# A change to a kernel

A Trainium2 kernel in raw Bass. Each change is traced through the code before it is run; then its result is given, and at the end why.

## The inputs

From the reference program:

~~~python
kernel_name = 'mk_gnn_resnorm_d4_gnn_r32_4e3367'
~~~

The reference program's inputs, by name, type and shape:

~~~text
x: float32 [3125, 128]
src: int32 [103125]
dst: int32 [103125]
edge_attr_32: float32 [103125, 32]
edge_type_50: int32 [103125]
L0_gnn_W: float32 [128, 128]
L0_gnn_att_src: float32 [4, 32]
L0_gnn_att_dst: float32 [4, 32]
L0_gnn_bias: float32 [128]
L0_gnn_bn_gamma: float32 [128]
L0_gnn_bn_beta: float32 [128]
L0_gnn_ln_gamma: float32 [128]
L0_gnn_ln_beta: float32 [128]
L0_gnn_res_W: float32 [128, 128]
L0_gnn_res_b: float32 [128]
L0_gnn_bnres_gamma: float32 [128]
L0_gnn_bnres_beta: float32 [128]
L1_gnn_W: float32 [128, 128]
L1_gnn_b: float32 [128]
L1_gnn_gamma: float32 [128]
L1_gnn_beta: float32 [128]
L2_gnn_bases: float32 [4, 128, 128]
L2_gnn_comps: float32 [50, 4]
L2_gnn_alpha: float32 [50, 1]
L3_gnn_W1: float32 [160, 256]
L3_gnn_b1: float32 [256]
L3_gnn_g1: float32 [256]
L3_gnn_be1: float32 [256]
L3_gnn_W2: float32 [256, 128]
L3_gnn_b2: float32 [128]
L3_gnn_Wu: float32 [256, 128]
L3_gnn_bu: float32 [128]
L3_gnn_gu: float32 [128]
L3_gnn_beu: float32 [128]
~~~

## The kernel

This version passes the check below. Parts that the changes do not touch are left out, as marked.

~~~python
from contextlib import ExitStack
import concourse.bass as bass
from concourse import mybir
F32 = mybir.dt.float32
BF16 = mybir.dt.bfloat16
F16 = mybir.dt.float16
I32 = mybir.dt.int32
ALU = mybir.AluOpType
ACT = mybir.ActivationFunctionType
AX_X = mybir.AxisListType.X
ENG = mybir.EngineType
P = 128
N, E, D = 3125, 103125, 128
HEADS, HC = 4, 32
EDIM, HID = 32, 256
REL, BASES = 50, 4
NT = -(-N // P)
LAST = N - (NT - 1) * P
NPAD = NT * P
PAD_NODE = NPAD - 1
ET = -(-E // P)
SLOTS = ET + NT - 1
SG = -(-SLOTS // P)
SPAD = SG * P
RING = 10
HALF = RING // 2
ITER = SLOTS // RING
# ... lines 28 to 30 left out
EDGE_AHEAD, COPY_AHEAD, SQUARES_AHEAD = 16, 15, 10
INV_STEPS = 12
MS = 5
COLS0 = D + 2 * HEADS + 1
COLS3 = HID + 1
NACC = 5
TRASH = NPAD
ACC_ROWS = NPAD + P
BIG = 1e30
EPS = 1e-5
STAGES = ["slots_made", "rows_made", "base_max", "att_made", "base_scale", "a_zeros", "edge_values", "slot_max_made", "carries_made",
          "max_made", "ex_argument", "loop_argument", "l0_attention_out", "x1_made", "h1_made",
          "zeros_made", "l1_ready", "scatter_rows_made", "l2_scaled", "l2_y_parts", "l2_coef_tail", "x3_made",
          "l3_w1_centered", "p_made", "l3_ready", "u_normed", "out_made"]
STAGE = {name: n + 1 for n, name in enumerate(STAGES)}
VECS = ["att_src", "att_dst", "bias", "bn_g", "bn_b", "ln_g", "ln_b", "res_b", "bnres_g", "bnres_b",
        "b_l1", "g_l1", "be_l1", "bu", "gu", "beu"]
def gnn_stack(nc, x, src_t, dst_t, typ_t, attr_t, W0, resW, vec, W1T, bases, comps, alpha, W1x, W1e, b1, g1, be1,
              W2, b2, Wu, out, layers=4):
    with ExitStack() as ctx:
        def sb(name, shape, dt=F32):
            return ctx.enter_context(nc.sbuf_tensor(name, shape, dt))
        def sem(name):
            return ctx.enter_context(nc.semaphore(name))
        events = {}
        def ev(name):
            if name not in events:
                events[name] = sem(name)
            return events[name]
        h_dram = nc.dram_tensor("h_dram", (NPAD, D), F32, kind="Internal").ap()
        as_dram = nc.dram_tensor("as_dram", (NPAD, HEADS), F32, kind="Internal").ap()
        p_dram = nc.dram_tensor("p_dram", (NPAD, HID), F32, kind="Internal").ap()
        slot_dram = [nc.dram_tensor(f"slot_dram{k}", (SPAD, 1), I32, kind="Internal").ap() for k in range(2)]
        acc_dram = [nc.dram_tensor(f"acc_dram{k}", (ACC_ROWS, D), F32, kind="Internal").ap() for k in range(NACC)]
        X = sb("X", [P, NT, D])
        H = sb("H", [P, NT, D])
        ACCB = sb("ACCB", [P, NT * COLS3])
# ... lines 68 to 74 left out
        ARENA = sb("ARENA", [P, SPAD * 21])
        def carve(buf, at, *dims):
            n = 1
            for d in dims:
                n *= d
            names = "abcd"[:len(dims)]
            return buf[:, at:at + n].rearrange("p (" + " ".join(names) + ") -> p " + " ".join(names),
                                               **dict(zip(names[1:], dims[1:])))
        AS = carve(ARENA, 0, SPAD, 4)
        ADAS = carve(ARENA, SPAD * 4, SPAD, 8)
        EXF = carve(ARENA, SPAD * 12, SPAD, 9)
        DR, SR, TR, DL, HI, LO, VALID, FIRST, SPARE = [carve(ARENA, SPAD * (12 + k), SG, P) for k in range(9)]
        RI = T12[:, 0:3 * SPAD].bitcast(I32).rearrange("p (k g l) -> p k g l", k=3, l=P)
        HII = T12[:, 3 * SPAD:4 * SPAD].bitcast(I32).rearrange("p (g l) -> p g l", l=P)
        HIC, LOC = ACCB[:, 0:SPAD], ACCB[:, SPAD:2 * SPAD]
        OHA = carve(ACCB[:, 2 * SPAD:2 * SPAD + RING * 64].bitcast(BF16), 0, 2, HALF, P)
        LOA = carve(ACCB[:, 2 * SPAD + RING * 64:2 * SPAD + RING * 128].bitcast(BF16), 0, 2, HALF, P)
        HIA = carve(ACCB[:, 2 * SPAD + RING * 128:2 * SPAD + RING * 141].bitcast(BF16), 0, 2, HALF, 26)
        OTA = carve(ACCB, 2 * SPAD + RING * 141, 2, HALF, P)
        VT, AT = carve(T12, 0, SG, HEADS, P), carve(T12, SPAD * 4, SG, HEADS, P)
        FT = carve(ACCB, 0, SG, HEADS, P)
        MT = carve(ACCB, 0, SPAD, HEADS)
        FIRSTC = T12[:, SPAD * 4:SPAD * 5]
        R_FM, R_LM, R_FD, R_LD, R_LINK, R_W = [ARENA[0:HEADS, SPAD * (12 + k):SPAD * (13 + k)] for k in (1, 2, 3, 4, 5, 8)]
        R_CF, R_CB, R_A = [ACCB[0:HEADS, SPAD * (4 + k):SPAD * (5 + k)] for k in range(3)]
        R_OUT = R_LD
        MSG0 = carve(ARENA, 0, MS, COLS0)
        COEF = carve(ARENA, 0, SPAD, BASES)
        YP = [carve(ARENA[:, o:o + NT * 2 * D].bitcast(F16), 0, NT, BASES * D)
              for o in (SPAD * 4, SPAD * 4 + NT * 2 * D)]
        l1r = SPAD * 4
        OHT = carve(ARENA[:, l1r:l1r + RING * 64].bitcast(BF16), 0, 2, HALF, P)
        OTT = carve(ARENA, l1r + RING * 64, 2, HALF, P)
        JUNK = carve(ARENA, l1r + RING * 192, 2, P)
        DUP = carve(ARENA, SPAD * 8, SPAD)
        FIRSTSRC = carve(ARENA, SPAD * 9, SPAD)
        l2r = SPAD * 4 + NT * BASES * D
        OH2 = carve(ARENA[:, l2r:l2r + P].bitcast(F16), 0, 2, P)
        OT2 = carve(ARENA[:, l2r + P:l2r + 2 * P].bitcast(F16), 0, 2, P)
        EQ = carve(ARENA, l2r + 4 * P, 2, P)
        MSG2 = carve(ARENA, l2r + 6 * P, 2, P)
        SRCH = ARENA[:, l2r + 8 * P:l2r + 8 * P + SPAD // 2].bitcast(F16)
        assert l2r + 8 * P + SPAD // 2 <= SPAD * 20
        PN = carve(ARENA, 0, NT, HID)
        l3r = NT * HID
        HC3 = carve(ARENA, l3r, RING3, HID)
        ZB = carve(ARENA, l3r + 2 * RING * HID, MS, HID)
        GE = carve(ARENA, l3r + 2 * RING * HID + MS * HID, MS, COLS3)
        A3 = carve(ARENA, l3r + 3 * RING * HID + MS * HID, RING, P)
        SQ = carve(ARENA, l3r + 4 * RING * HID, 2, HID)
        DLC = sb("DLC", [P, SPAD])
        SRC = sb("SRC", [P, SPAD])
        SRCI = sb("SRCI", [P, SPAD], I32)
        TYC = sb("TYC", [P, SPAD])
        SCI = ARENA[:, SPAD * 20:SPAD * 21].bitcast(I32)
        ttab = sb("ttab", [1, 2, SPAD], I32)
        iota = sb("iota", [P, P])
        iotab = sb("iotab", [P, P], BF16)
# ... lines 133 to 136 left out
        identh = sb("identh", [P, P], F16)
        tri = sb("tri", [P, P])
        ones = sb("ones", [P, P])
        VEC = sb("VEC", [P, len(VECS), D])
        B1 = sb("B1", [P, HID])
# ... lines 142 to 147 left out
        W1Ts = sb("W1Ts", [P, D])
        bas = sb("bas", [P, BASES, D])
        coef = sb("coef", [REL, BASES + 1])
        W1xs = sb("W1xs", [P, HID])
        W1es = sb("W1es", [EDIM, HID])
        W2s = sb("W2s", [P, 2, D])
        W2T = carve(ARENA, SPAD * 20, 2, D)
        W2U = carve(ARENA, SPAD * 20 + 2 * D, 2, D)
        Wus = sb("Wus", [P, 2, D])
        ADN = sb("ADN", [P, NT, 8])
        SMN = sb("SMN", [P, 4, NT, 4])
        DIS = sb("DIS", [P, 2, NT])
        HAS = sb("HAS", [P, NT])
# ... lines 161 to 169 left out
        SS = sb("SS", [P, 4, RING3])
        istage = sb("istage", [P, 2, HALF], I32)
        GR = sb("GR", [P, RING, D])
        OH = sb("OH", [P, MS, P])
        WIDE = ctx.enter_context(nc.psum_tensor("WIDE", [P, 7 * 512], F32))
        LASTB = ctx.enter_context(nc.psum_tensor("LASTB", [P, 512], F32))
        def bank(b, n=512):
            return LASTB[:, 0:n] if b == 7 else WIDE[:, b * 512:b * 512 + n]
        NODES = WIDE[:, 0:NT * D].rearrange("p (t f) -> p t f", f=D)
        def V(name):
            return VEC[:, VECS.index(name), :]
        def over_tiles(v):
            return v.unsqueeze(1).broadcast_to([P, NT, v.shape[-1]])
        def over_features(v, n=D):
            return v.unsqueeze(2).broadcast_to([P, v.shape[1], n])
# ... lines 185 to 187 left out
        stage_done = sem("stage_done")
# ... lines 189 to 191 left out
        WLOADS = 14 + len(VECS)
        class Chain:
            def __init__(self, eng, s):
                self.eng, self.s, self.n = eng, s, 0
            def __call__(self, ins):
                ins.then_inc(self.s, 1)
                self.n += 1
                self.eng.wait_ge(self.s, self.n)
        ctx.enter_context(nc.allow_non_contiguous_dma(reason="columns of the slot tables, once"))
        block = ctx.enter_context(nc.Block())
        def steps3(engine, body):
            with engine.Fori(0, ITER3) as i:
                for q in range(RING3):
                    body(i, q)
            for q in range(SLOTS - ITER3 * RING3):
                body(ITER3, q)
        def exists(i, q):
            return not isinstance(i, int) or i * RING3 + q < SLOTS
        def fills3(i, q):
            return i * (RING3 // RING) + (q // RING + 1)
        def tile_registers(engine, i, ahead=0, step=RING):
            return nc.values_load_multi_w_load_instructions(
                ttab[0:1, 1, bass.ds(i * step + ahead, RING)], engines=[engine], min_val=0, max_val=NT - 1,
                skip_runtime_bounds_check_because="the slot table is clamped to the node tiles when it is made")[1]
        @block.sync
        def _(sp):
            def store_nodes(table, tile):
                return sp.dma_start(table.rearrange("(t p) f -> p t f", p=P), tile)
            sp.dma_start(jendi[0:1, 0, :], dst_t[:, P - 1:P].rearrange("t a -> a t")).then_inc(ev("ends_loaded"), 16)
            sp.wait_ge(ev("x_padding_zero"), 1)
            sp.dma_start(X[:, 0:NT - 1, :], x[0:(NT - 1) * P, :].rearrange("(t p) f -> p t f", p=P)).then_inc(ev("x_loaded"), 16)
            sp.dma_start(X[0:LAST, NT - 1, :], x[(NT - 1) * P:N, :]).then_inc(ev("x_loaded"), 16)
            w = [(W0s[:, :], W0), (resWs[:, :], resW), (W1Ts[:, :], W1T),
                 (bas[:, :, :], bases.rearrange("b d f -> d b f")),
                 (coef[:, 0:BASES], comps), (coef[:, BASES:BASES + 1], alpha),
                 (W1xs[:, :], W1x), (W1es[:, :], W1e),
                 (W2s[:, :, :], W2.rearrange("(k p) f -> p k f", p=P)),
                 (Wus[:, :, :], Wu.rearrange("(k p) f -> p k f", p=P)),
                 (B1[:, :], b1.partition_broadcast(P)), (G1[:, :], g1.partition_broadcast(P)),
# ... lines 231 to 233 left out
            for dst, s in w:
                sp.dma_start(dst, s).then_inc(weights_loaded, 16)
            sp.wait_ge(stage_done, STAGE["slots_made"])
            for k in range(2):
                sp.dma_start(slot_dram[k].rearrange("(g p) a -> p (g a)", p=P), sloti[:, k, :]).then_inc(ev("slots_stored"), 16)
            sp.wait_ge(ev("slots_stored"), 32)
            for k in range(2):
                sp.dma_start(ttab[0:1, k, :], slot_dram[k].rearrange("s a -> a s")).then_inc(ev("slots_loaded"), 16)
            sp.wait_ge(stage_done, STAGE["att_made"])
            store_nodes(as_dram, ADN[:, :, 4:8]).then_inc(ev("as_stored"), 16)
            store_nodes(h_dram, H[:, :, :]).then_inc(ev("h0_stored"), 16)
            if layers > 1:
                sp.wait_ge(stage_done, STAGE["h1_made"])
                store_nodes(h_dram, H[:, :, :]).then_inc(ev("h1_stored"), 16)
            if layers > 2:
                sp.wait_ge(stage_done, STAGE["zeros_made"])
                for k in range(NACC):
                    sp.dma_start(acc_dram[k].rearrange("(t p) f -> p t f", p=P),
                                 carve(T12, 0, NT + 1, D)).then_inc(ev("acc_zero_stored"), 16)
                sp.wait_ge(ev("scatters_done"), 1)
                for k, dst in enumerate([T1, T2, ACC1, ACC1B, H[:, :, :]]):
                    sp.dma_start(dst, acc_dram[k][0:NPAD, :].rearrange("(t p) f -> p t f", p=P)).then_inc(ev("acc_loaded"), 16)
            if layers > 3:
                sp.wait_ge(stage_done, STAGE["p_made"])
                store_nodes(p_dram, PN).then_inc(ev("p_stored"), 16)
                with sp.Fori(0, ITER) as i:
                    tiles = nc.values_load_multi_w_load_instructions(
                        ttab[0:1, 0, bass.ds(i * RING, RING)], engines=[ENG.SP], min_val=0, max_val=ET - 1,
                        skip_runtime_bounds_check_because="the slot table is clamped to the edge tiles when it is made")[1]
                    for q in range(RING):
                        sp.wait_ge(ev("l3_edge_part"), i * RING + q + 1)
                        sp.dma_start(A3[0:EDIM, q, :], attr_t[bass.ds(tiles[q], 1), :].rearrange("a (f e) -> (a f) e", f=EDIM)
                                     ).then_inc(attr_landed[q], 16)
            sp.wait_ge(stage_done, STAGE["out_made"])
            sp.dma_start(out[0:(NT - 1) * P, :].rearrange("(t p) f -> p t f", p=P), X[:, 0:NT - 1, :]).then_inc(ev("out_stored"), 16)
            sp.dma_start(out[(NT - 1) * P:N, :], X[0:LAST, NT - 1, :]).then_inc(ev("out_stored"), 16)
            sp.wait_ge(ev("out_stored"), 32)
        @block.gpsimd
        def _(pool):
            pool.iota(iota[:, :], pattern=[[1, P]], base=0, channel_multiplier=0,
                      allow_small_or_imprecise_dtypes=True).then_inc(ev("iotas"), 1)
            pool.iota(pcol[:, :], pattern=[[0, 1]], base=0, channel_multiplier=1,
                      allow_small_or_imprecise_dtypes=True).then_inc(ev("iotas"), 1)
            pool.iota(jcol[:, :], pattern=[[P, SG]], base=0, channel_multiplier=1,
                      allow_small_or_imprecise_dtypes=True).then_inc(ev("iotas"), 1)
            pool.iota(jend[0:1, 1, :], pattern=[[1, ET]], base=0, channel_multiplier=0,
                      allow_small_or_imprecise_dtypes=True).then_inc(ev("iotas"), 1)
            pool.wait_ge(stage_done, STAGE["slots_made"])
            for k, table in enumerate((dst_t, src_t, typ_t)):
# ... lines 283 to 286 left out
            def carry_waits():
                pool.sem_inc(ev("pool_waits_met"), 1)
# ... lines 289 to 350 left out
        def _(pe):
            def transpose_nodes(tile):
                for t in range(NT):
                    last = pe.transpose(NODES[:, t, :], tile[:, t, :], ident[:, :])
                return last
            def project(tile_t, w):
                for t in range(NT):
                    last = pe.matmul(NODES[:, t, :], tile_t[:, t, :], w, start=True, stop=True)
                return last
            def node_sums(tile, n):
                pe.wait_ge(bn_in, n)
                for t in range(NT):
                    k = P if t < NT - 1 else LAST
                    last = pe.matmul(bank(7, D), ones[0:k, :], tile[0:k, t, :], start=(t == 0), stop=(t == NT - 1))
                last.then_inc(bn_sums, 1)
# ... lines 366 to 465 left out
            if layers > 1:
# ... lines 467 to 469 left out
                project(T1, W1Ts[:, :]).then_inc(ev("l1_h"), 1)
                pe.wait_ge(stage_done, STAGE["l1_ready"])
                pe.sem_inc(ev("l1_sums"), RING)
                pe.sem_inc(ev("l1_types_turned"), 2)
                pe.sem_inc(ev("l1_coefs"), 2)
                def sources(j, r):
                    pe.wait_ge(ev("l1_repeats"), j + 1)
                    pe.matmul(bank(2 + r, P), SRCH[:, bass.ds(j, 1)].broadcast_to([P, P]), identh[:, :], start=True, stop=True
                              ).then_inc(ev("l1_sources"), 1)
                sources(0, 0)
                with pe.Fori(0, ITER) as i:
                    for h in range(2):
# ... lines 482 to 493 left out
                            pe.wait_ge(landed[q], i * 16 + (2 * ITER * 16 + 16))
                            pe.matmul(bank(q % 2, D), OH[:, q % MS, :], GR[:, q, :], start=True, stop=True
                                      ).then_inc(ev("l1_sums"), 1)
                        pe.wait_ge(ev("l1_types_copied"), n)
                        for k in range(HALF):
                            c = 3 * P + k * BASES
                            last = pe.matmul(bank(4 + h)[:, c:c + BASES], OTT[0:REL, h, k, :], coef[:, 0:BASES], start=True, stop=True)
                        last.then_inc(ev("l1_coefs"), 1)
            if layers > 2:
                pe.wait_ge(stage_done, STAGE["l2_scaled"])
                transpose_nodes(T1).then_inc(ev("l2_xt"), 1)
                pe.wait_ge(ev("l2_xt_copied"), 1)
                for t in range(NT):
                    if t >= 4:
                        pe.wait_ge(ev("l2_y_copied"), t - 3)
                    pe.matmul(bank(t % 4), T2[:, t, :], bas[:, :, :].rearrange("p b f -> p (b f)"), start=True, stop=True
                              ).then_inc(ev("l2_y"), 1)
                pe.wait_ge(stage_done, STAGE["l2_y_parts"])
                for name in ("l2_turned", "l2_gathered", "l2_summed"):
                    pe.sem_inc(ev(name), 2)
                def turn(j, r):
                    pe.wait_ge(ev("l2_onehot"), j + 3)
                    pe.wait_ge(ev("l2_turned_copied"), j + 1)
                    pe.wait_ge(ev("l2_equal"), j + 1)
                    pe.transpose(bank(r, 64).bitcast(F16), OH2[:, r, :], identh[:, :])
                    pe.matmul(bank(6 + r, P), SRCH[:, bass.ds(j, 1)].broadcast_to([P, P]), identh[:, :], start=True, stop=True
                              ).then_inc(ev("l2_turned"), 1)
                def gather(j, r, t):
                    pe.wait_ge(ev("l2_turned_copied"), j + 3)
                    pe.wait_ge(ev("l2_mixed"), j + 1)
                    for k, part in enumerate(YP):
                        last = pe.matmul(bank(2 + r), OT2[:, r, :], part[:, bass.ds(t, 1), :].rearrange("p a b -> p (a b)"),
                                         start=(k == 0), stop=(k == 1))
                    last.then_inc(ev("l2_gathered"), 1)
                ts = tile_registers(ENG.PE, 0)
                turn(0, 0)
                turn(1, 1)
                gather(0, 0, ts[0])
                turn(2, 0)
                gather(1, 1, ts[1])
                with pe.Fori(0, ITER) as i:
                    ts = tile_registers(ENG.PE, i, 2)
                    for q in range(RING):
                        j = i * RING + q
                        r = q % 2
                        pe.wait_ge(ev("l2_mixed"), j + 3)
                        pe.wait_ge(ev("l2_equal"), j + 3)
                        pe.wait_ge(ev("l2_sum_copied"), j + 1)
                        pe.matmul(bank(4 + r, D), EQ[:, r, :], MSG2[:, r, :], start=True, stop=True).then_inc(ev("l2_summed"), 1)
                        turn(j + 3, 1 - r)
                        gather(j + 2, r, ts[q])
            if layers > 3:
                pe.wait_ge(stage_done, STAGE["x3_made"])
                transpose_nodes(X).then_inc(ev("l3_xt"), 1)
                pe.wait_ge(ev("l3_xt_copied"), 1)
                pe.wait_ge(stage_done, STAGE["l3_w1_centered"])
                for t in range(NT):
                    if t >= 4:
                        pe.wait_ge(ev("l3_p_copied"), t - 3)
                    pe.matmul(bank(t % 4, HID), T1[:, t, :], W1xs[:, :], start=True, stop=True).then_inc(ev("l3_p"), 1)
                pe.wait_ge(ev("l3_p_copied"), NT)
                pe.sem_inc(ev("l3_sums"), MS)
                pe.sem_inc(ev("l3_edge_part"), RING)
                def edge_part(i, q):
                    pe.wait_ge(attr_landed[q % RING], fills3(i, q) * 16)
                    pe.wait_ge(ev("l3_edge_copied"), i * RING3 + q + 1)
                    pe.matmul(bank(5 + q % 2, HID), A3[0:EDIM, q % RING, :], W1es[:, :], start=True, stop=True
                              ).then_inc(ev("l3_edge_part"), 1)
                def sum_step(i, q):
                    if exists(i, q + EDGE_AHEAD):
                        edge_part(i, q + EDGE_AHEAD)
                    j = i * RING3 + q
                    pe.wait_ge(ev("l3_sums_added"), j + 1)
                    pe.wait_ge(ev("l3_gelu"), j + 1 + MS)
                    pe.wait_ge(ev("l3_onehot"), j + 1)
                    pe.matmul(bank(q % MS, COLS3), OH[:, q % MS, :], GE[:, q % MS, :], start=True, stop=True
                              ).then_inc(ev("l3_sums"), 1)
                pe.wait_ge(stage_done, STAGE["l3_ready"])
                for q in range(EDGE_AHEAD):
                    edge_part(0, q)
                steps3(pe, sum_step)
                pe.wait_ge(ev("l3_sums_added"), SLOTS + MS)
                for k in range(2):
                    last = pe.transpose(WIDE[:, k * P:(k + 1) * P], W2s[:, k, :], ident[:, :])
# ... lines 578 to 593 left out
        def _(act):
            link = Chain(act, act_step)
            devs = [0]
            def copy(dst, src):
                return act.activation(dst, src, ACT.Copy)
            def deviation(n):
                devs[0] += 1
                act.wait_ge(var_ready, devs[0])
                act.activation(stat[:, 2, 0:n], stat[:, 1, 0:n], ACT.Sqrt).then_inc(dev_ready, 1)
# ... lines 603 to 627 left out
            act.wait_ge(ev("l0_xt2"), 1)
            copy(ACC1, NODES).then_inc(ev("l0_xt2_copied"), 1)
            deviation(D)
            deviation(NT)
            if layers > 1:
                deviation(2 * NT)
                act.wait_ge(ev("l1_xt"), 1)
                copy(T1, NODES).then_inc(ev("l1_xt_copied"), 1)
                act.sem_inc(ev("l1_coefs_copied"), 2)
                with act.Fori(0, ITER) as i:
                    for h in range(2):
# ... lines 639 to 641 left out
                        copy(OTT[:, h, :, :].rearrange("p k e -> p (k e)"), bank(4 + h).bitcast(BF16)[:, 0:HALF * P]
                             ).then_inc(ev("l1_types_copied"), 1)
                        act.wait_ge(ev("l1_coefs"), n + 2)
                        copy(COEF[:, bass.ds(i * RING + h * HALF, HALF), :],
# ... lines 646 to 649 left out
            if layers > 2:
                act.wait_ge(ev("l2_xt"), 1)
                copy(T2, NODES).then_inc(ev("l2_xt_copied"), 1)
                for t in range(NT):
                    act.wait_ge(ev("l2_y"), t + 1)
                    copy(YP[0][:, t, :], bank(t % 4)).then_inc(ev("l2_y_high"), 1)
                act.sem_inc(ev("l2_turned_copied"), 2)
                act.sem_inc(ev("l2_sum_copied"), 2)
                act.sem_inc(ev("l2_mixed_first"), 2)
                def copy_turned(j, r):
                    act.wait_ge(ev("l2_turned"), j + 3)
                    act.wait_ge(ev("l2_gathered"), j + 1)
                    copy(OT2[:, r, :], bank(r, 64).bitcast(F16)).then_inc(ev("l2_turned_copied"), 1)
                def mix_first(j, r):
                    act.wait_ge(ev("l2_gathered"), j + 3)
                    act.wait_ge(ev("l2_summed"), j + 1)
                    act.activation(MSG2[:, r, :], bank(2 + r, D), ACT.Copy,
                                   scale=COEF[:, bass.ds(j, 1), 0:1].rearrange("p a b -> p (a b)")
                                   ).then_inc(ev("l2_mixed_first"), 1)
                copy_turned(0, 0)
                copy_turned(1, 1)
                act.wait_ge(stage_done, STAGE["l2_coef_tail"])
                mix_first(0, 0)
                copy_turned(2, 0)
                with act.Fori(0, ITER) as i:
                    for q in range(RING):
                        j = i * RING + q
                        r = q % 2
                        mix_first(j + 1, 1 - r)
                        act.wait_ge(ev("l2_summed"), j + 3)
                        act.wait_ge(landed[q], i * 16 + 3 * ITER * 16)
                        copy(GR[:, q, :], bank(4 + r, D)).then_inc(ev("l2_sum_copied"), 1)
                        copy_turned(j + 3, 1 - r)
                deviation(NT)
            if layers > 3:
                act.wait_ge(ev("l3_xt"), 1)
                copy(T1, NODES).then_inc(ev("l3_xt_copied"), 1)
                act.sem_inc(ev("l3_edge_copied"), 2)
                act.sem_inc(ev("l3_squares"), 2)
                act.sem_inc(ev("l3_gelu"), MS)
                def copy_edge_part(i, q):
                    j = i * RING3 + q
                    act.wait_ge(ev("l3_edge_part"), j + 1 + RING)
                    act.wait_ge(ev("l3_scaled"), j + 1)
                    copy(HC3[:, q % RING3, :], bank(5 + q % 2, HID)).then_inc(ev("l3_edge_copied"), 1)
                def squares(i, q):
                    c = q % RING3
                    act.wait_ge(landed[q % RING], fills3(i, q) * 16 + 4 * ITER * 16)
                    act.wait_ge(ev("l3_squares"), i * RING3 + q + 1)
                    act.activation(SQ[:, q % 2, :], HC3[:, c, :], ACT.Square, accum_out=SS[:, 0, c:c + 1]
                                   ).then_inc(ev("l3_squares"), 1)
                def gelu_step(i, q):
                    if exists(i, q + COPY_AHEAD):
                        copy_edge_part(i, q + COPY_AHEAD)
                    if exists(i, q + SQUARES_AHEAD):
                        squares(i, q + SQUARES_AHEAD)
                    j = i * RING3 + q
                    act.wait_ge(ev("l3_normed"), j + 1)
                    act.wait_ge(ev("l3_sums"), j + 1)
                    act.activation(GE[:, q % MS, 0:HID], ZB[:, q % MS, :], ACT.Gelu).then_inc(ev("l3_gelu"), 1)
                act.wait_ge(stage_done, STAGE["l3_ready"])
                for q in range(COPY_AHEAD):
                    copy_edge_part(0, q)
# ... lines 713 to 728 left out
        def _(v):
            link = Chain(v, dve_step)
            devs, bns, stages = [0], [0], []
            def made(name):
                v.sem_inc(stage_done, STAGE[name] - len(stages))
                stages.extend([name] * (STAGE[name] - len(stages)))
            def tt(out, a, b, op):
                return v.tensor_tensor(out, a, b, op)
            def ts1(out, a, s, op, s2=None, op2=None):
                if op2 is None:
                    return v.tensor_scalar(out, a, s, None, op)
                return v.tensor_scalar(out, a, s, s2, op, op2)
            def inverse_deviation(n):
                devs[0] += 1
                v.wait_ge(dev_ready, devs[0])
                link(v.reciprocal(stat[:, 3, 0:n], stat[:, 2, 0:n]))
            def layer_norm(dst, src, centered):
                link(v.tensor_reduce(stat[:, 0, 0:NT], src, AX_X, ALU.add))
                link(ts1(stat[:, 0, 0:NT], stat[:, 0, 0:NT], 1.0 / D, ALU.mult))
                link(tt(centered, src, over_features(stat[:, 0, 0:NT]), ALU.subtract))
                link(tt(dst, centered, centered, ALU.mult))
                link(v.tensor_reduce(stat[:, 1, 0:NT], dst, AX_X, ALU.add))
                link(ts1(stat[:, 1, 0:NT], stat[:, 1, 0:NT], 1.0 / D, ALU.mult, EPS, ALU.add))
                v.sem_inc(var_ready, 1)
                inverse_deviation(NT)
                link(tt(dst, centered, over_features(stat[:, 3, 0:NT]), ALU.mult))
            def affine(tile, gain, shift):
                link(tt(tile, tile, over_tiles(gain), ALU.mult))
                link(tt(tile, tile, over_tiles(shift), ALU.add))
# ... lines 758 to 771 left out
                link(tt(tile, tile, over_tiles(shift), ALU.add))
            def leaky(out, z):
                return v.scalar_tensor_tensor(out=out, in0=z, scalar=0.2, in1=z, op0=ALU.mult, op1=ALU.max)
            v.memset(X[:, NT - 1, :], 0.0).then_inc(ev("x_padding_zero"), 1)
            link(v.memset(ones[:, :], 1.0))
            v.wait_ge(ev("iotas"), 4)
            link(ts1(ident[:, :], iota[:, :], pcol[:, 0:1], ALU.is_equal))
# ... lines 779 to 833 left out
            link(v.tensor_copy(wsum[:, 2:4], bank(7, 2)))
            link(ts1(bas[:, :, :], bas[:, :, :], wsum[:, 3:4], ALU.mult))
            link(ts1(coef[:, 0:BASES], coef[:, 0:BASES], wsum[0:REL, 2:3], ALU.mult))
            link(v.memset(OTA[:, 0, 0, :], 0.0))
            link(v.memset(AS[:, SLOTS:SPAD, :], 0.0))
            link(v.memset(ADAS[:, SLOTS:SPAD, :], 0.0))
            made("a_zeros")
# ... lines 841 to 843 left out
            with v.Fori(0, ITER) as i:
                for h in range(2):
# ... lines 846 to 855 left out
                    for q in range(h * HALF, (h + 1) * HALF):
                        v.wait_ge(landed[q], i * 16 + 16)
                    v.tensor_copy(AS[:, bass.ds(at, HALF), :], GR[:, h * HALF:(h + 1) * HALF, 0:HEADS]).then_inc(ev("a_ring_free"), HALF)
            v.wait_ge(ev("a_ring_free"), SLOTS + RING)
            v.wait_ge(ev("a_adas_copied"), 2 * ITER + 2)
            v.wait_ge(ev("a_onehot_read"), 2 * ITER + 2)
# ... lines 862 to 931 left out
            def zero_sums():
                link(v.memset(ACCB[:, :], 0.0))
            def add_sums(name, acc, q, j, t, credit, banks=MS):
                v.wait_ge(ev(name + "_sums"), j + 1 + credit)
                v.wait_ge(ev(name + "_sums_added"), j + banks)
                a = acc[:, bass.ds(t, 1), :].rearrange("p a b -> p (a b)")
                tt(a, a, bank(q % banks, acc.shape[-1]), ALU.add).then_inc(ev(name + "_sums_added"), 1)
# ... lines 939 to 959 left out
            EXL = SMN[:, 1, :, :]
# ... lines 961 to 988 left out
            if layers > 1:
# ... lines 990 to 1010 left out
                with v.Fori(0, ITER) as i:
# ... lines 1012 to 1031 left out
                    add_sums("l1", ACC1, RING - 1, i * RING + RING - 1, tiles[RING - 1], RING, 2)
                v.wait_ge(ev("l1_repeats"), SLOTS + 2)
                link(ts1(FIRSTSRC, DUP, 0.5, ALU.is_lt))
                link(v.scalar_tensor_tensor(out=FIRSTSRC, in0=SRC[:, :], scalar=trashcol[:, 1:2], in1=FIRSTSRC,
# ... lines 1036 to 1038 left out
                made("scatter_rows_made")
                v.wait_ge(ev("l1_sums_added"), SLOTS + 2)
                v.wait_ge(ev("h1_stored"), 16)
                v.wait_ge(ev("acc_zero_stored"), 16 * NACC)
# ... lines 1043 to 1049 left out
            if layers > 2:
                link(tt(T1, X[:, :, :], over_features(DIS[:, 1, :]), ALU.mult))
                made("l2_scaled")
                for t in range(NT):
                    v.wait_ge(ev("l2_y_high"), t + 1)
                    tt(YP[1][:, t, :], bank(t % 4), YP[0][:, t, :], ALU.subtract).then_inc(ev("l2_y_copied"), 1)
                v.wait_ge(ev("l2_y_copied"), NT)
                link(v.memset(COEF[:, SLOTS:SPAD, :], 0.0))
                made("l2_y_parts")
                made("l2_coef_tail")
                v.sem_inc(ev("l2_onehot"), 2)
                v.sem_inc(ev("l2_equal"), 2)
                v.sem_inc(ev("l2_mixed"), 2)
                def onehot(j, r):
                    v.wait_ge(ev("l2_turned"), j + 1)
                    ts1(OH2[:, r, :], iotab[:, :], DLC[:, bass.ds(j, 1)], ALU.is_equal).then_inc(ev("l2_onehot"), 1)
                def equal(j, r):
                    v.wait_ge(ev("l2_turned"), j + 3)
                    v.wait_ge(ev("l2_summed"), j + 1)
                    ts1(EQ[:, r, :], bank(6 + r, P), SRC[:, bass.ds(j, 1)], ALU.is_equal).then_inc(ev("l2_equal"), 1)
                onehot(0, 0)
                onehot(1, 1)
                onehot(2, 0)
                equal(0, 0)
                with v.Fori(0, ITER) as i:
                    for q in range(RING):
                        j = i * RING + q
                        r = q % 2
                        def mix(b):
                            v.scalar_tensor_tensor(out=MSG2[:, r, :], in0=bank(2 + r)[:, b * D:(b + 1) * D],
                                                   scalar=COEF[:, bass.ds(j, 1), b:b + 1].rearrange("p a b -> p (a b)"),
                                                   in1=MSG2[:, r, :], op0=ALU.mult, op1=ALU.add
                                                   ).then_inc(ev("l2_mixed" if b == BASES - 1 else "l2_mixing"), 1)
                        v.wait_ge(ev("l2_mixed_first"), j + 3)
                        mix(1)
                        onehot(j + 3, 1 - r)
                        v.wait_ge(ev("l2_mixing"), j * 2 + 1)
                        mix(2)
                        equal(j + 1, 1 - r)
                        v.wait_ge(ev("l2_mixing"), j * 2 + 2)
                        mix(3)
                v.wait_ge(ev("acc_loaded"), 16 * NACC)
                for part in (T2, ACC1, ACC1B, H[:, :, :]):
                    link(tt(T1, T1, part, ALU.add))
                link(tt(T1, T1, over_features(DIS[:, 1, :]), ALU.mult))
                link(tt(X[:, :, :], X[:, :, :], T1, ALU.add))
                layer_norm(X[:, :, :], X[:, :, :], T2)
            if layers > 3:
                made("x3_made")
                for n, w in enumerate((W1xs[:, :], W1es[:, :], B1[:, :])):
                    k = w.shape[0]
                    link(v.tensor_reduce(wsum[0:k, n:n + 1], w, AX_X, ALU.add))
                    link(ts1(wsum[0:k, n:n + 1], wsum[0:k, n:n + 1], -1.0 / HID, ALU.mult))
# ... lines 1103 to 1105 left out
                for t in range(NT):
                    v.wait_ge(ev("l3_p"), t + 1)
                    tt(PN[:, t, :], bank(t % 4, HID), B1[:, :], ALU.add).then_inc(ev("l3_p_copied"), 1)
                v.wait_ge(ev("l3_p_copied"), NT)
                made("p_made")
                zero_sums()
                link(v.memset(GE, 1.0))
                v.sem_inc(ev("l3_sums_added"), MS)
                v.sem_inc(ev("l3_scaled"), RING3)
                made("l3_ready")
                def inverse(i, q, n):
# ... lines 1117 to 1155 left out
                def add_step(i, q):
                    if q % RING == 0:
                        tiles[:] = tile_registers(ENG.DVE, i, q, RING3)
                    if exists(i, q + 2):
                        norm(i, q + 2)
                    add_sums("l3", ACC3, q, i * RING3 + q, tiles[q % RING], MS)
# ... lines 1162 to 1179 left out
def kernel(**inputs):
# ... lines 1181 to 1185 left out
    def feed(name, a):
        a = np.ascontiguousarray(a)
        arrays[name] = a
        return nc.dram_tensor(name, a.shape, mybir.dt.from_np(a.dtype), kind="ExternalInput").ap()
    def tiles_of_edges(a, pad):
        whole = np.full((ET * P,) + a.shape[1:], pad, a.dtype)
        whole[:E] = a
        return whole.reshape((ET, P) + a.shape[1:])
# ... lines 1194 to 1211 left out
        W1x=feed("in_l3_w1x", g["L3_gnn_W1"][:D]),
        W1e=feed("in_l3_w1e", g["L3_gnn_W1"][D:]),
# ... lines 1214 to 1220 left out
    out = nc.dram_tensor("out_0", (N, D), F32, kind="ExternalOutput").ap()
# ... lines 1222 to 1225 left out
~~~

## The check

Each version is built for the chip and then run in the instruction-level simulator with its race detector on. The run must end, and the outputs must be finite and agree with the reference within bounds. A version can fail by a data race, a semaphore race, a deadlock, NaN or inf, wrong values, a read of memory that it has not written, or a refusal by the build. The simulator fills memory that was never written with NaN and refuses most reads of bytes that still belong to an earlier tile.

## Change 1, to the kernel above

~~~diff
--- before.py
+++ after.py
@@ -104,15 +104,15 @@
               for o in (SPAD * 4, SPAD * 4 + NT * 2 * D)]
         l1r = SPAD * 4
         OHT = carve(ARENA[:, l1r:l1r + RING * 64].bitcast(BF16), 0, 2, HALF, P)
-        OTT = carve(ARENA, l1r + RING * 64, 2, HALF, P)
+        OTT = carve(ARENA[:, l1r + RING * 64:l1r + RING * 128].bitcast(BF16), 0, 2, HALF, P)
         JUNK = carve(ARENA, l1r + RING * 192, 2, P)
         DUP = carve(ARENA, SPAD * 8, SPAD)
         FIRSTSRC = carve(ARENA, SPAD * 9, SPAD)
         l2r = SPAD * 4 + NT * BASES * D
         OH2 = carve(ARENA[:, l2r:l2r + P].bitcast(F16), 0, 2, P)
         OT2 = carve(ARENA[:, l2r + P:l2r + 2 * P].bitcast(F16), 0, 2, P)
-        EQ = carve(ARENA, l2r + 4 * P, 2, P)
-        MSG2 = carve(ARENA, l2r + 6 * P, 2, P)
+        EQ = carve(ACCB, 0, MS, P)
+        MSG2 = carve(ACCB, MS * P, 2, MS, P)
         SRCH = ARENA[:, l2r + 8 * P:l2r + 8 * P + SPAD // 2].bitcast(F16)
         assert l2r + 8 * P + SPAD // 2 <= SPAD * 20
         PN = carve(ARENA, 0, NT, HID)
@@ -148,8 +148,9 @@
         W1Ts = sb("W1Ts", [P, D])
         bas = sb("bas", [P, BASES, D])
         coef = sb("coef", [REL, BASES + 1])
+        coefb = sb("coefb", [REL, 3, BASES], BF16)
         W1xs = sb("W1xs", [P, HID])
-        W1es = sb("W1es", [EDIM, HID])
+        W1es = sb("W1es", [P, HID])
         W2s = sb("W2s", [P, 2, D])
         W2T = carve(ARENA, SPAD * 20, 2, D)
         W2U = carve(ARENA, SPAD * 20 + 2 * D, 2, D)
@@ -218,13 +219,13 @@
             def store_nodes(table, tile):
                 return sp.dma_start(table.rearrange("(t p) f -> p t f", p=P), tile)
             sp.dma_start(jendi[0:1, 0, :], dst_t[:, P - 1:P].rearrange("t a -> a t")).then_inc(ev("ends_loaded"), 16)
-            sp.wait_ge(ev("x_padding_zero"), 1)
+            sp.wait_ge(ev("padding_zero"), 1)
             sp.dma_start(X[:, 0:NT - 1, :], x[0:(NT - 1) * P, :].rearrange("(t p) f -> p t f", p=P)).then_inc(ev("x_loaded"), 16)
             sp.dma_start(X[0:LAST, NT - 1, :], x[(NT - 1) * P:N, :]).then_inc(ev("x_loaded"), 16)
             w = [(W0s[:, :], W0), (resWs[:, :], resW), (W1Ts[:, :], W1T),
                  (bas[:, :, :], bases.rearrange("b d f -> d b f")),
                  (coef[:, 0:BASES], comps), (coef[:, BASES:BASES + 1], alpha),
-                 (W1xs[:, :], W1x), (W1es[:, :], W1e),
+                 (W1xs[:, :], W1x), (W1es[0:EDIM, :], W1e),
                  (W2s[:, :, :], W2.rearrange("(k p) f -> p k f", p=P)),
                  (Wus[:, :, :], Wu.rearrange("(k p) f -> p k f", p=P)),
                  (B1[:, :], b1.partition_broadcast(P)), (G1[:, :], g1.partition_broadcast(P)),
@@ -256,6 +257,7 @@
             if layers > 3:
                 sp.wait_ge(stage_done, STAGE["p_made"])
                 store_nodes(p_dram, PN).then_inc(ev("p_stored"), 16)
+                sp.wait_ge(stage_done, STAGE["l3_ready"])
                 with sp.Fori(0, ITER) as i:
                     tiles = nc.values_load_multi_w_load_instructions(
                         ttab[0:1, 0, bass.ds(i * RING, RING)], engines=[ENG.SP], min_val=0, max_val=ET - 1,
@@ -494,10 +496,13 @@
                             pe.wait_ge(landed[q], i * 16 + (2 * ITER * 16 + 16))
                             pe.matmul(bank(q % 2, D), OH[:, q % MS, :], GR[:, q, :], start=True, stop=True
                                       ).then_inc(ev("l1_sums"), 1)
-                        pe.wait_ge(ev("l1_types_copied"), n)
-                        for k in range(HALF):
-                            c = 3 * P + k * BASES
-                            last = pe.matmul(bank(4 + h)[:, c:c + BASES], OTT[0:REL, h, k, :], coef[:, 0:BASES], start=True, stop=True)
+                            if k == 2:
+                                pe.wait_ge(ev("l1_types_copied"), n)
+                            for kk in ((), (), (0, 1), (2, 3), (4,))[k]:
+                                c = 3 * P + kk * BASES
+                                for part in range(3):
+                                    last = pe.matmul(bank(4 + h)[:, c:c + BASES], OTT[0:REL, h, kk, :], coefb[:, part, :],
+                                                     start=(part == 0), stop=(part == 2))
                         last.then_inc(ev("l1_coefs"), 1)
             if layers > 2:
                 pe.wait_ge(stage_done, STAGE["l2_scaled"])
@@ -509,39 +514,42 @@
                     pe.matmul(bank(t % 4), T2[:, t, :], bas[:, :, :].rearrange("p b f -> p (b f)"), start=True, stop=True
                               ).then_inc(ev("l2_y"), 1)
                 pe.wait_ge(stage_done, STAGE["l2_y_parts"])
-                for name in ("l2_turned", "l2_gathered", "l2_summed"):
-                    pe.sem_inc(ev(name), 2)
-                def turn(j, r):
+                pe.sem_inc(ev("l2_turned"), 2)
+                pe.sem_inc(ev("l2_gathered"), 2)
+                pe.sem_inc(ev("l2_summed"), MS)
+                def turn(j, q):
                     pe.wait_ge(ev("l2_onehot"), j + 3)
                     pe.wait_ge(ev("l2_turned_copied"), j + 1)
                     pe.wait_ge(ev("l2_equal"), j + 1)
-                    pe.transpose(bank(r, 64).bitcast(F16), OH2[:, r, :], identh[:, :])
-                    pe.matmul(bank(6 + r, P), SRCH[:, bass.ds(j, 1)].broadcast_to([P, P]), identh[:, :], start=True, stop=True
+                    pe.transpose(bank(5 + (q + 1) % 2)[:, 2 * P:2 * P + P // 2].bitcast(F16), OH2[:, q % 2, :], identh[:, :])
+                    pe.matmul(bank(7, P), SRCH[:, bass.ds(j, 1)].broadcast_to([P, P]), identh[:, :], start=True, stop=True
                               ).then_inc(ev("l2_turned"), 1)
-                def gather(j, r, t):
+                def gather(j, q, t):
                     pe.wait_ge(ev("l2_turned_copied"), j + 3)
                     pe.wait_ge(ev("l2_mixed"), j + 1)
                     for k, part in enumerate(YP):
-                        last = pe.matmul(bank(2 + r), OT2[:, r, :], part[:, bass.ds(t, 1), :].rearrange("p a b -> p (a b)"),
+                        last = pe.matmul(bank(q % MS), OT2[:, q % 2, :], part[:, bass.ds(t, 1), :].rearrange("p a b -> p (a b)"),
                                          start=(k == 0), stop=(k == 1))
                     last.then_inc(ev("l2_gathered"), 1)
                 ts = tile_registers(ENG.PE, 0)
                 turn(0, 0)
-                turn(1, 1)
-                gather(0, 0, ts[0])
-                turn(2, 0)
-                gather(1, 1, ts[1])
+                for j in range(3):
+                    turn(j + 1, j + 1)
+                    gather(j, j, ts[j])
                 with pe.Fori(0, ITER) as i:
-                    ts = tile_registers(ENG.PE, i, 2)
+                    ts = tile_registers(ENG.PE, i, 3)
                     for q in range(RING):
                         j = i * RING + q
-                        r = q % 2
-                        pe.wait_ge(ev("l2_mixed"), j + 3)
-                        pe.wait_ge(ev("l2_equal"), j + 3)
+                        pe.wait_ge(ev("l2_mixed"), j + 1 + MS)
+                        pe.wait_ge(ev("l2_equal"), j + 2)
                         pe.wait_ge(ev("l2_sum_copied"), j + 1)
-                        pe.matmul(bank(4 + r, D), EQ[:, r, :], MSG2[:, r, :], start=True, stop=True).then_inc(ev("l2_summed"), 1)
-                        turn(j + 3, 1 - r)
-                        gather(j + 2, r, ts[q])
+                        pe.wait_ge(ev("l2_turned_copied"), j + 6)
+                        for k in range(2):
+                            last = pe.matmul(bank(5 + q % 2, D), EQ[:, q % MS, :], MSG2[:, k, q % MS, :], start=(k == 0), stop=(k == 1))
+                        last.then_inc(ev("l2_summed"), 1)
+                        pe.wait_ge(ev("l2_sum_copied"), j + 2)
+                        turn(j + 4, q + 4)
+                        gather(j + 3, q + 3, ts[q])
             if layers > 3:
                 pe.wait_ge(stage_done, STAGE["x3_made"])
                 transpose_nodes(X).then_inc(ev("l3_xt"), 1)
@@ -557,7 +565,7 @@
                 def edge_part(i, q):
                     pe.wait_ge(attr_landed[q % RING], fills3(i, q) * 16)
                     pe.wait_ge(ev("l3_edge_copied"), i * RING3 + q + 1)
-                    pe.matmul(bank(5 + q % 2, HID), A3[0:EDIM, q % RING, :], W1es[:, :], start=True, stop=True
+                    pe.matmul(bank(5 + q % 2, HID), A3[:, q % RING, :], W1es[:, :], start=True, stop=True
                               ).then_inc(ev("l3_edge_part"), 1)
                 def sum_step(i, q):
                     if exists(i, q + EDGE_AHEAD):
@@ -655,31 +663,33 @@
                     copy(YP[0][:, t, :], bank(t % 4)).then_inc(ev("l2_y_high"), 1)
                 act.sem_inc(ev("l2_turned_copied"), 2)
                 act.sem_inc(ev("l2_sum_copied"), 2)
-                act.sem_inc(ev("l2_mixed_first"), 2)
-                def copy_turned(j, r):
+                def copy_turned(j, q):
                     act.wait_ge(ev("l2_turned"), j + 3)
                     act.wait_ge(ev("l2_gathered"), j + 1)
-                    copy(OT2[:, r, :], bank(r, 64).bitcast(F16)).then_inc(ev("l2_turned_copied"), 1)
-                def mix_first(j, r):
+                    copy(OT2[:, q % 2, :], bank(5 + (q + 1) % 2)[:, 2 * P:2 * P + P // 2].bitcast(F16)
+                         ).then_inc(ev("l2_turned_copied"), 1)
+                def mix_first(j, q):
                     act.wait_ge(ev("l2_gathered"), j + 3)
                     act.wait_ge(ev("l2_summed"), j + 1)
-                    act.activation(MSG2[:, r, :], bank(2 + r, D), ACT.Copy,
-                                   scale=COEF[:, bass.ds(j, 1), 0:1].rearrange("p a b -> p (a b)")
-                                   ).then_inc(ev("l2_mixed_first"), 1)
+                    for b in (1, 0):
+                        last = act.activation(MSG2[:, b, q % MS, :], bank(q % MS)[:, b * D:(b + 1) * D], ACT.Copy,
+                                              scale=COEF[:, bass.ds(j, 1), b:b + 1].rearrange("p a b -> p (a b)"))
+                    last.then_inc(ev("l2_mixed_first"), 1)
                 copy_turned(0, 0)
                 copy_turned(1, 1)
                 act.wait_ge(stage_done, STAGE["l2_coef_tail"])
                 mix_first(0, 0)
-                copy_turned(2, 0)
+                copy_turned(2, 2)
+                mix_first(1, 1)
+                copy_turned(3, 3)
                 with act.Fori(0, ITER) as i:
                     for q in range(RING):
                         j = i * RING + q
-                        r = q % 2
-                        mix_first(j + 1, 1 - r)
-                        act.wait_ge(ev("l2_summed"), j + 3)
+                        mix_first(j + 2, q + 2)
+                        act.wait_ge(ev("l2_summed"), j + 1 + MS)
                         act.wait_ge(landed[q], i * 16 + 3 * ITER * 16)
-                        copy(GR[:, q, :], bank(4 + r, D)).then_inc(ev("l2_sum_copied"), 1)
-                        copy_turned(j + 3, 1 - r)
+                        copy(GR[:, q, :], bank(5 + q % 2, D)).then_inc(ev("l2_sum_copied"), 1)
+                        copy_turned(j + 4, q + 4)
                 deviation(NT)
             if layers > 3:
                 act.wait_ge(ev("l3_xt"), 1)
@@ -772,7 +782,8 @@
                 link(tt(tile, tile, over_tiles(shift), ALU.add))
             def leaky(out, z):
                 return v.scalar_tensor_tensor(out=out, in0=z, scalar=0.2, in1=z, op0=ALU.mult, op1=ALU.max)
-            v.memset(X[:, NT - 1, :], 0.0).then_inc(ev("x_padding_zero"), 1)
+            link(v.memset(W1es[:, :], 0.0))
+            v.memset(X[:, NT - 1, :], 0.0).then_inc(ev("padding_zero"), 1)
             link(v.memset(ones[:, :], 1.0))
             v.wait_ge(ev("iotas"), 4)
             link(ts1(ident[:, :], iota[:, :], pcol[:, 0:1], ALU.is_equal))
@@ -834,6 +845,10 @@
             link(v.tensor_copy(wsum[:, 2:4], bank(7, 2)))
             link(ts1(bas[:, :, :], bas[:, :, :], wsum[:, 3:4], ALU.mult))
             link(ts1(coef[:, 0:BASES], coef[:, 0:BASES], wsum[0:REL, 2:3], ALU.mult))
+            for part in range(3):
+                link(v.tensor_copy(coefb[:, part, :], coef[:, 0:BASES]))
+                if part < 2:
+                    link(tt(coef[:, 0:BASES], coef[:, 0:BASES], coefb[:, part, :], ALU.subtract))
             link(v.memset(OTA[:, 0, 0, :], 0.0))
             link(v.memset(AS[:, SLOTS:SPAD, :], 0.0))
             link(v.memset(ADAS[:, SLOTS:SPAD, :], 0.0))
@@ -1058,36 +1073,36 @@
                 made("l2_y_parts")
                 made("l2_coef_tail")
                 v.sem_inc(ev("l2_onehot"), 2)
-                v.sem_inc(ev("l2_equal"), 2)
-                v.sem_inc(ev("l2_mixed"), 2)
-                def onehot(j, r):
+                v.sem_inc(ev("l2_equal"), 1)
+                v.sem_inc(ev("l2_mixed"), MS)
+                def onehot(j, q):
                     v.wait_ge(ev("l2_turned"), j + 1)
-                    ts1(OH2[:, r, :], iotab[:, :], DLC[:, bass.ds(j, 1)], ALU.is_equal).then_inc(ev("l2_onehot"), 1)
-                def equal(j, r):
+                    ts1(OH2[:, q % 2, :], iotab[:, :], DLC[:, bass.ds(j, 1)], ALU.is_equal).then_inc(ev("l2_onehot"), 1)
+                def equal(j, q):
                     v.wait_ge(ev("l2_turned"), j + 3)
                     v.wait_ge(ev("l2_summed"), j + 1)
-                    ts1(EQ[:, r, :], bank(6 + r, P), SRC[:, bass.ds(j, 1)], ALU.is_equal).then_inc(ev("l2_equal"), 1)
+                    ts1(EQ[:, q % MS, :], bank(7, P), SRC[:, bass.ds(j, 1)], ALU.is_equal).then_inc(ev("l2_equal"), 1)
                 onehot(0, 0)
                 onehot(1, 1)
-                onehot(2, 0)
+                onehot(2, 2)
                 equal(0, 0)
+                onehot(3, 3)
+                equal(1, 1)
                 with v.Fori(0, ITER) as i:
                     for q in range(RING):
                         j = i * RING + q
-                        r = q % 2
                         def mix(b):
-                            v.scalar_tensor_tensor(out=MSG2[:, r, :], in0=bank(2 + r)[:, b * D:(b + 1) * D],
+                            v.scalar_tensor_tensor(out=MSG2[:, 0, q % MS, :], in0=bank(q % MS)[:, b * D:(b + 1) * D],
                                                    scalar=COEF[:, bass.ds(j, 1), b:b + 1].rearrange("p a b -> p (a b)"),
-                                                   in1=MSG2[:, r, :], op0=ALU.mult, op1=ALU.add
+                                                   in1=MSG2[:, 0, q % MS, :], op0=ALU.mult, op1=ALU.add
                                                    ).then_inc(ev("l2_mixed" if b == BASES - 1 else "l2_mixing"), 1)
-                        v.wait_ge(ev("l2_mixed_first"), j + 3)
-                        mix(1)
-                        onehot(j + 3, 1 - r)
-                        v.wait_ge(ev("l2_mixing"), j * 2 + 1)
+                        v.wait_ge(ev("l2_mixed_first"), j + 1)
                         mix(2)
-                        equal(j + 1, 1 - r)
-                        v.wait_ge(ev("l2_mixing"), j * 2 + 2)
+                        onehot(j + 4, q + 4)
+                        equal(j + 2, q + 2)
+                        v.wait_ge(ev("l2_mixing"), j + 1)
                         mix(3)
+                equal(SLOTS + 2, SLOTS + 2)
                 v.wait_ge(ev("acc_loaded"), 16 * NACC)
                 for part in (T2, ACC1, ACC1B, H[:, :, :]):
                     link(tt(T1, T1, part, ALU.add))
@@ -1096,7 +1111,7 @@
                 layer_norm(X[:, :, :], X[:, :, :], T2)
             if layers > 3:
                 made("x3_made")
-                for n, w in enumerate((W1xs[:, :], W1es[:, :], B1[:, :])):
+                for n, w in enumerate((W1xs[:, :], W1es[0:EDIM, :], B1[:, :])):
                     k = w.shape[0]
                     link(v.tensor_reduce(wsum[0:k, n:n + 1], w, AX_X, ALU.add))
                     link(ts1(wsum[0:k, n:n + 1], wsum[0:k, n:n + 1], -1.0 / HID, ALU.mult))
@@ -1110,6 +1125,7 @@
                 made("p_made")
                 zero_sums()
                 link(v.memset(GE, 1.0))
+                link(v.memset(A3, 0.0))
                 v.sem_inc(ev("l3_sums_added"), MS)
                 v.sem_inc(ev("l3_scaled"), RING3)
                 made("l3_ready")
~~~

### Trace

1. Hunks in diff order.
   - OTT becomes bf16.
   - EQ moves to ACCB columns 0..639 (MS slots), and MSG2 to ACCB 640..1919 (2 halves × MS).
   - `coefb` is new, and W1es grows to 128 partitions.
   - `x_padding_zero` is renamed `padding_zero`, the W1es load takes rows 0:EDIM, and SP gains a wait on `l3_ready`.
   - The layer 1 coefficient matmuls become three bf16 parts, spread over k.
   - Layer 2 on PE: gather banks 0..4, sum banks 5/6, turned one-hot in columns 256..319 of banks 6/5, source row in bank 7. Lookahead is 4 for turn and 3 for gather.
   - `edge_part` contracts 128 rows.
   - ACT mixes bases 1 and 0.
   - DVE: W1es memset, the `coefb` split, mixes 2 and 3, a final `equal(SLOTS + 2, ...)`, the W1es slice, and an A3 memset.

2. Constants: NT = 25, ET = 806, SLOTS = 830, SPAD = 896, ITER = 83. ACCB has 25·257 = 6425 columns. RING = 10 divides by 5 and by 2, so `q % MS` and `q % 2` equal `j % MS` and `j % 2`.

3. Are W1es rows 32..127 written, and before the load? `link(v.memset(W1es[:, :], 0.0))` completes before the X memset increments `padding_zero`. SP waits for that before its loads, so the weight DMA lands on top of the zeros. A3 rows 32..127 get `v.memset(A3, 0.0)`. SP and PE both wait for `l3_ready`, so the added wait closes the A3 write pair. The dependency has no cycle: DVE needs nothing from the SP edge loop to reach `l3_ready`.

4. What does the A3 memset cover? l3r = 6400, so A3 is 15360..16639. GE ends at 6400+6400+1285 = 14085. Old OH2/OT2 lie in 16384..16639. The last ACT write to OT2 precedes `l3_xt_copied` on ACT, then PE's `l3_p`, then DVE. Ordered.

5. Layer 1. `coefb` holds the value, the residual, and the residual of that, so three bf16 parts keep fp32 accuracy. Both operands are bf16. Each kk runs its three parts back to back, start on part 0. The Trainium skill says a first matmul clears the bank's bits, not data, so finished columns stay. By k = 2 the types copy is waited for, and all kk 0..4 are covered by `((), (), (0, 1), (2, 3), (4,))`. The `l1_coefs_copied` wait is among lines left out.

6. Layer 2 start. turn(0) needs onehot ≥ 3. turn(1) needs equal ≥ 2 = 1 + equal(0), which follows onehot(2), which needs turned ≥ 3, met by turn(0). turn(2) needs equal(1), after onehot(3), turned ≥ 4. turn(3) needs equal ≥ 4, so equal(2), in DVE's loop at j = 0. That needs `l2_mixed_first` ≥ 1, met after gather(0), and turned ≥ 5, met by turn(2). Sum 0 needs mixed ≥ 6, equal ≥ 2 and turned_copied ≥ 6, the last being copy_turned(3), which waits turned ≥ 6. All arrive; no cycle.

7. Middle trip j = 100. gather(103) waits mixed ≥ 104 = 5 + mixes 0..98, the former user of its bank. turn(104) writes bank 6, whose sum 99 was copied by `l2_sum_copied` ≥ 102. Sum 101 writes bank 6 after turned_copied ≥ 107 = 2 + copies 0..104. turn(104) needs equal ≥ 105, i.e. equal(103), from DVE's j = 101; this needs mixed_first ≥ 102 and turned ≥ 106, available from turn(103). Bank 7 is single, but each turn waits for the preceding equal. No bank conflict here.

8. MSG2 reuse: mix_first(j) waits summed ≥ j+1 = 5 + sums 0..j−5. equal has the same distance. DVE's mix(2) waits for both ACT products through FIFO order and `last.then_inc`; mix(3) waits mixing ≥ j+1. The PE pair over k adds both halves, so the arithmetic is all four bases. Could turn's start flag spoil the pair? The pair is adjacent on PE, so no.

9. Tail. Turns run to 833, needing equal ≥ 834 = 1 + equal(0..832). The loop gives equal up to 831, and `equal(SLOTS + 2, SLOTS + 2)` gives 832. No deadlock. Indices up to 833 stay below 896.

10. Moving EQ and MSG2 to ACCB raises a question: who else uses ACCB in this interval? SP does, after `sp.wait_ge(ev("scatters_done"), 1)`: `for k, dst in enumerate([T1, T2, ACC1, ACC1B, H[:, :, :]])`. The ACC1 definition is left out. Its size is 3200 columns, two make 6400 of 6425, and `zero_sums` clears only ACCB, so ACC1/ACC1B very probably tile ACCB.

11. Which EQ/MSG2 accesses precede that load? Sum 829 waits mixed ≥ 835, so DVE is through mix(3) of 829, and equal(831) precedes it. ACT's mix_first(830) and (831) precede its copy of sum 829. PE reads end before that copy, and the last scatter follows `l2_sum_copied`. Those are ordered.

12. equal(832) stands after mix(3) of 829 on DVE and writes EQ slot 2, ACCB 256..383. It waits turned ≥ 835 and summed ≥ 833, neither of which holds back SP. Its increment is awaited only by turn(833), which PE issues after sum 829. copy_turned(833) follows ACT's copy of sum 829. The chain sum 829 → copy → scatter → `scatters_done` → load never passes equal(832). DVE's `acc_loaded` wait comes after equal(832) and does not hold the DMA back. The load and equal(832) are thus two unordered writes. Before the change EQ was in ARENA, and the corresponding equal touched nothing SP loads. Only unseen pool waits or an unusual ACC1 placement could close this.

13. Weighing: numbers, banks and counters of the new pipeline close on the printed lines. The one open place is the trailing equal(832) against the accumulator load into ACCB. In time the DVE write would come well before the scatter chain ends, so values would probably survive, but an ordering-based detector should report it. The forecast is a data race, with uncertainty from the omitted ACC1 and scatter lines.

Verdict before the run: it fails with a data race (chance of passing: 42 in 100).

### Result

The version failed with a data race.

~~~text
RaceCondition: Single-core race (core 0)
WRITE(ACCB) without proper synchronization with prior op WRITE(ACCB) which is DVE instruction #12916, but this WRITE is only synchronized with DVE instructions through #12915. The current op is SDMA packets on HWDGE queue of SP (qSPDynamicHW) engines 0,1,2,3,4,5,6,7,8,9,10,11,12,13,14,15 (#46 on engine 0).
Prior Instruction I-6156 : DVE TensorScalarPtr wait:S[l2_summed]>=833 out=[dt.float32@ACCB_set+256:[[6425, 128], [1, 128]]] in=[dt.float32@LASTB_set:[[512, 128], [1, 128]], dt.float32@SRC_set+832:[[896, 128], [1, 1]]] op0=AluOpType.is_equal reverse0=False op1=AluOpType.bypass reverse1=False apply_transpose=False is_tensor_scalar_addr=False is_scalar_tensor_tensor=False is_tensor_tensor_scan=False negate_second_output=False  update:S[l2_equal]++1
Current Instruction I-106 :  SP DMACopy out=[dt.float32@ACCB_set:[[6425, 128], [128, 25], [1, 128]]] in=[dt.float32@acc_dram2_set:[[512, 32], [16384, 25], [1, 512]]] queue=qSPDynamicHW mode=Copy oob_is_err=True cce_op=AluOpType.bypass single_packet=False dst_dge_shape=(262144, 4, 512, 25, 1048576, 32, 0, 1) ant_dge_precooked=False  update:S[acc_loaded]+=16
  F
~~~

## Trying a fix

Step 12 found it: DVE #12916 is equal(832), with `l2_summed` >= 833, SRC column 832 and ACCB+256; the SP copy from acc_dram2 into ACCB knows DVE only through #12915. SP needs `l2_equal` at 1 + 833 = 834 before the accumulator loads.

~~~diff
--- before.py
+++ after.py
@@ -253,4 +253,5 @@
                                  carve(T12, 0, NT + 1, D)).then_inc(ev("acc_zero_stored"), 16)
                 sp.wait_ge(ev("scatters_done"), 1)
+                sp.wait_ge(ev("l2_equal"), SLOTS + 4)
                 for k, dst in enumerate([T1, T2, ACC1, ACC1B, H[:, :, :]]):
                     sp.dma_start(dst, acc_dram[k][0:NPAD, :].rearrange("(t p) f -> p t f", p=P)).then_inc(ev("acc_loaded"), 16)
~~~

The 834th and last increment of `l2_equal` belongs to equal(832), so the load follows that write and every earlier DVE access. Nothing equal(832) waits for, turn(832) and sum 827, depends on SP's loads, so no cycle arises. The remaining risk is a race on MSG2, if the left-out scatter waits do not carry ACT's last mixes, or a later fault in layer 3 that this one hid. Both look unlikely. Chance of passing: 87 in 100.

The patched version passed the check.

The run confirms that one SP wait for `l2_equal` at 834 removes the race, with no fault behind it; the patched version was not run on a chip. The patch cures the fault and undoes no line of the change. Only the ACC1 load needs it, yet `T1`, `T2`, `ACC1B` and `H` now wait too, so their possible overlap with equal(832) is given up. The wait could stand just before the ACC1 copy; SP issues its loads in program order, so that would free only `T1` and `T2`.

## Why change 1 failed

The deciding rule is that two writes to the same bytes need an ordering; the message applies it, and the Trainium skill's overview also calls unsynchronised access to the same memory a real hazard. Before the change `EQ` lay in ARENA, which SP's accumulator loads never write. The last call there, equal(830), also stood before mix(3) of 829, which sum 829 waits for. The change both moved `EQ` into ACCB and added a call after the last mix, one that no wait before the loads covers.

On a chip a late DVE write would corrupt ACC1 columns, but the scatter chain is long, so the bad order is unlikely; not run.

The trace in hindsight. The forecast was right, and step 12 decided it. Step 10 rested on the left-out ACC1 definition, "very probably tile ACCB"; the message settles that ACC1 starts at ACCB column 0 with 25 tiles of 128. Step 11's scatter order and step 12's "unseen pool waits" rested on left-out lines; the result shows that none covered the call, and the patched version passes once SP waits for it. Step 13's remark that values would probably survive was not tested.

To carry over. When a scratch buffer moves into memory that a later DMA fills, trace the DMA's wait back to the last access, read or write, of each engine there, including a trailing call after the loop whose increment feeds only lookahead work.
